# A change to a kernel

A Trainium2 kernel in raw Bass. Each change is traced through the code before it is run; then its result is given, and at the end why.

## The inputs

The reference program's inputs, by name, type and shape:

~~~text
x: float32 [256, 512]
src: int32 [8192]
dst: int32 [8192]
edge_attr_512: float32 [8192, 512]
node_vec1: float32 [256, 1]
L0_gnn_gcn_W: float32 [7, 512, 512]
L0_gnn_gcn_b: float32 [7, 512]
L0_gnn_norm_g: float32 [7, 512]
L0_gnn_norm_b: float32 [7, 512]
L0_gnn_vn_emb: float32 [512]
L0_gnn_vn_W1: float32 [6, 512, 512]
L0_gnn_vn_b1: float32 [6, 512]
L0_gnn_vn_g: float32 [6, 512]
L0_gnn_vn_beta: float32 [6, 512]
L0_gnn_vn_W2: float32 [6, 512, 512]
L0_gnn_vn_b2: float32 [6, 512]
L1_gnn_f_w1: float32 [64, 16]
L1_gnn_f_b1: float32 [16]
L1_gnn_f_w2: float32 [16, 16]
L1_gnn_f_b2: float32 [16]
L1_gnn_s1_w: float32 [4, 16, 512]
L1_gnn_s1_b: float32 [4, 512]
L1_gnn_b1_w: float32 [4, 16, 512]
L1_gnn_b1_b: float32 [4, 512]
L1_gnn_wq: float32 [4, 512, 512]
L1_gnn_bq: float32 [4, 512]
L1_gnn_wk: float32 [4, 512, 512]
L1_gnn_bk: float32 [4, 512]
L1_gnn_wv: float32 [4, 512, 512]
L1_gnn_bv: float32 [4, 512]
L1_gnn_wo: float32 [4, 512, 512]
L1_gnn_bo: float32 [4, 512]
L1_gnn_s2_w: float32 [4, 16, 512]
L1_gnn_s2_b: float32 [4, 512]
L1_gnn_b2_w: float32 [4, 16, 512]
L1_gnn_b2_b: float32 [4, 512]
L1_gnn_m_w1: float32 [4, 512, 512]
L1_gnn_m_b1: float32 [4, 512]
L1_gnn_m_w2: float32 [4, 512, 512]
L1_gnn_m_b2: float32 [4, 512]
L2_gnn_wc: float32 [512, 512]
L2_gnn_wn: float32 [512, 512]
L2_gnn_bias: float32 [512]
L3_gnn_path_coeffs: float32 [64]
L3_gnn_path_indices: int32 [64, 3]
~~~

## The kernel

This version passes the check below. Parts that the changes do not touch are left out, as marked.

~~~python
from contextlib import ExitStack
import concourse.bass as bass
import concourse.mybir as mybir
import numpy as np
F32 = mybir.dt.float32
BF16 = mybir.dt.bfloat16
I32 = mybir.dt.int32
ALU = mybir.AluOpType
ACT = mybir.ActivationFunctionType
AX = mybir.AxisListType
P = 128
N = 256
NT = N // P
D = 512
# ... lines 15 to 17 left out
LAYERS = 7
# ... lines 19 to 21 left out
NF = 32
NC = 16
# ... lines 24 to 43 left out
SUMS_AT = 3
ZERO_CUT = (2, 8)
HOT = 8
LINKS = 28
FILL_L1_IN, FILL_L3 = (11, 6), 8
TURNED = 8
BY_PE = 5
BY_ACT = 3
HALFWAY = 5
INDEG = 5
FILL_FIRST = 6
LN_EPS = 1e-5
# ... lines 56 to 62 stand in the diff
DEN_SHIFT = float(40 * np.log(2.0))
DEN_TINY = float(2.0 ** -60)
TWO_PI = 2 * np.pi
PI_A = 6.28125
PI_B = float(np.floor((TWO_PI - PI_A) * 2 ** 24) / 2 ** 24)
PI_C = float(TWO_PI - PI_A - PI_B)
ROUND = 12582912.0
PI_CLIP = 3.1415925
COL_A = [("norm_g", LAYERS), ("norm_b", LAYERS), ("vn_emb", 1), ("vn_g", LAYERS - 1), ("vn_beta", LAYERS - 1)]
COL_B = [("vn_b1", LAYERS - 1), ("vn_b2", LAYERS - 1), ("bq", BLOCKS), ("bk", BLOCKS), ("m_b1", BLOCKS)]
def column_table():
    at, col = {}, 0
# ... lines 75 to 80 left out
TR_L2 = LAYERS
VN_OUT = 2
class Steps:
    def __init__(self, eng, sem):
        self.eng, self.sem, self.base, self.n = eng, sem, 0, 0
    def link(self, ins):
        self.mark(ins)
        self.await_marked()
# ... lines 89 to 91 left out
    def await_marked(self):
        self.eng.wait_ge(self.sem, self.base + self.n)
    def enter(self, it, per):
        self.outer, self.start, self.per = self.base, self.base + self.n, per
        self.base, self.n = it * per + self.start, 0
    def leave(self, times):
        assert self.n == self.per, self.n
        self.base, self.n = self.start, self.per * times
def gnn_stack_kernel(nc, A, out):
    COL, NCOL_A, NCOL_B = column_table()
    ctx = ExitStack()
    with ctx:
        def sb(name, shape, dt=F32):
            return ctx.enter_context(nc.sbuf_tensor(name, shape, dt))
        def sem(name):
            return ctx.enter_context(nc.semaphore(name))
        PS = ctx.enter_context(nc.psum_tensor("PS", [P, 8, 512], F32))
# ... lines 109 to 118 left out
        def region(k, n=1):
            return R[:, 1024 * k:1024 * (k + n)]
# ... lines 121 to 128 left out
        hv = as_c(region(0))
        ind = region(1)[:, 0:N]
        md = as_c(region(2))
        ex = as_t(region(3))
        mex = as_t(region(4))
        rec = as_c(region(5))
        z = as_c(region(6))
        gb = region(8, 2).rearrange("p (k n) -> p k n", k=4)
        qT = as_c(region(0))
        kT = as_c(region(1))
        v = as_t(region(2))
        prob = region(3, 2).rearrange("p (t h n) -> p t h n", t=NT, h=HEADS)
        probT = region(5, 2).rearrange("p (t h n) -> p t h n", t=NT, h=HEADS)
        oT = as_c(region(7))
        mT = as_c(region(0))
        tail = sb("tail", [P, 8 * D])
        brow = tail[:, 0:4 * D]
        tabw = tail[:, 4 * D:6 * D].rearrange("q (i d) -> q i d", i=2)
# ... lines 147 to 156 left out
        dst_i = region(2)[:, 0:ET].bitcast(I32)
        src_i = sb("src_i", [P, ET], I32)
        src_f, src_n = (region(2)[:, i * ET:(i + 1) * ET] for i in (2, 3))
# ... lines 160 to 164 left out
        hot_s = region(0).bitcast(BF16).rearrange("p (k n) -> p k n", k=HOT)
        hot_d = region(1).bitcast(BF16).rearrange("p (k n) -> p k n", k=HOT)
# ... lines 167 to 178 left out
        zero, ln_tiny, den_shift, one, ln_eps = (consts[:, i:i + 1] for i in range(5))
# ... lines 180 to 189 left out
        vmv = sb("vmv", [P, 2])
        vvar = sb("vvar", [P, 2])
        scrap = region(5)[:, 0:CT * P].rearrange("p (c n) -> p c n", c=CT)
        hmax = sb("hmax", [P, CT])
        vraw = sb("vraw", [P, CT])
        hmax_b = sb("hmax_b", [P, CT])
        vmax = sb("vmax", [P, CT])
        mmax = sb("mmax", [P, CT])
        floor = sb("floor", [P, CT])
        shift = sb("shift", [P, CT])
        smax = sb("smax", [P, NT * HEADS])
# ... lines 201 to 212 stand in the diff
        ce = region(7)[0:NC, 3 * N:4 * N]
        condT = spare[:, 0:N]
        pick = spare[:, 2 * N:2 * N + NT * BY_PE * P].rearrange("p (t e) -> p t e", t=NT)
        src_first = sb("src_first", [P, BY_PE])
        def strip(g):
            return slice(32 * g, 32 * g + NC + 2)
        b1_rows = spare[0:1, N + 256:N + 256 + (LAYERS - 1) * D]
        path = sb("path", [1, PATHS * 3], I32)
        set_path = sb("set_path", [1, SETS * 4], I32)
        path_raw = sb("path_raw", [1, PATHS * 3], I32)
        coef = sb("coef", [P, PATHS])
        x_in, edges_in, par_in, gb_in = map(sem, ["x_in", "edges_in", "par_in", "gb_in"])
        noise_in, path_in = map(sem, ["noise_in", "path_in"])
# ... lines 226 to 233 left out
        zeroed, consts_set, edges_f, hot_ready, src_squared, src_hot, hot_used, cnt_set, cntT_done, cntT_set = map(
            sem, ["zeroed", "consts_set", "edges_f", "hot_ready", "src_squared", "src_hot", "hot_used", "cnt_set",
                  "cntT_done", "cntT_set"])
        par_turned, cols_set = map(sem, ["par_turned", "cols_set"])
        angle_set, emb_set, cond_a, cond_z, cond_e, cond_s, cond_b, cond_set = map(
            sem, ["angle_set", "emb_set", "cond_a", "cond_z", "cond_e", "cond_s", "cond_b", "cond_set"])
        st_set, ln_var, ln_est, ln_out, tr_done, yT_done = map(
            sem, ["st_set", "ln_var", "ln_est", "ln_out", "tr_done", "yT_done"])
        bias_added = sem("bias_added")
        dve_step, act_step, pool_step = sem("dve_step"), sem("act_step"), sem("pool_step")
        b1_in, hT_ready, hv_set, vn_hidden, vn_var, vn_est, vn_act, vn_half, vn_set = map(
            sem, ["b1_in", "hT_ready", "hv_set", "vn_hidden", "vn_var", "vn_est", "vn_act", "vn_half", "vn_set"])
# ... lines 246 to 248 left out
        tab_done, tab_ones, y_ready, yT_ready, q_done, k_done, v_done, q_ready, k_ready, v_ready = map(
            sem, ["tab_done", "tab_ones", "y_ready", "yT_ready", "q_done", "k_done", "v_done", "q_ready", "k_ready",
# ... lines 251 to 280 left out
        def _(sp):
            def load_w(i, weight, bias):
                sp.dma_start(wbuf[i], rows(weight)).then_inc(w_in[i], 16)
                if bias is not None:
                    sp.dma_start(bias_of(i), spread(one_row(bias))).then_inc(w_in[i], 16)
            def spread(row):
                return row.to_broadcast([P, D])
            def load_tab(i, b):
                ws, bs, wb, bb = [("s1_w", "s1_b", "b1_w", "b1_b"), ("s2_w", "s2_b", "b2_w", "b2_b")][i]
                for g in range(4):
                    weight, bias = ((ws, bs), (wb, bb))[g // 2]
                    sp.dma_start(tabw[32 * g:32 * g + NC, i, :], A["L1_gnn_" + weight][b, :, :]).then_inc(tabw_in[i], 16)
                    sp.dma_start(tabw[32 * g + NC:32 * g + NC + 1, i, :],
# ... lines 294 to 301 stand in the diff
            sp.dma_start(x[:], nodes(A["x"])).then_inc(x_in, 16)
            for tile, names in ((par_a, COL_A), (par_b, COL_B)):
                r = 0
                for name, n in names:
                    full = ("L1_gnn_" if name in ("bq", "bk", "m_b1") else "L0_gnn_") + name
                    a = A[full]
                    a = a.rearrange("(c p) -> c p", p=P) if n == 1 else a.rearrange("l (c p) -> (l c) p", p=P)
                    sp.dma_start(tile[r:r + CT * n, :], a).then_inc(par_in, 16)
                    r += CT * n
            sp.dma_start(path_raw[:], A["L3_gnn_path_indices"].rearrange("(a k) c -> a (k c)", a=1)).then_inc(path_in, 16)
            sp.dma_start(coef[:], one_row(A["L3_gnn_path_coeffs"]).to_broadcast([P, PATHS])).then_inc(path_in, 16)
            load_w(0, A["L0_gnn_gcn_W"][0], A["L0_gnn_gcn_b"][0])
            load_w(1, A["L0_gnn_vn_W1"][0], None)
            load_w(2, A["L0_gnn_vn_W2"][0], None)
            sp.dma_start(b1_rows, A["L0_gnn_vn_b1"].rearrange("(a l) d -> a (l d)", a=1)).then_inc(b1_in, 16)
            for k, name in enumerate(("norm_g", "norm_b")):
                sp.dma_start(gb[:, k, :], A["L0_gnn_" + name][LAYERS - 1:LAYERS, :].to_broadcast([P, D])).then_inc(gb_in, 16)
# ... lines 319 to 327 stand in the diff
                    if g and at:
                        sp.wait_ge(x2_in[g], 16 * (at // PIECE))
                    sp.dma_start(part[EDGE_AT[g]][:, at:at + PIECE, :], rows_of[:, START[g] + at:START[g] + at + PIECE, :]
                                 ).then_inc(x2_in[g], 16)
            edge_group(0)
            def conv_weights(l):
                sp.wait_ge(conv_done, l * 2)
                sp.wait_ge(bias_added, l)
                sp.dma_start(wbuf[0], rows(A["L0_gnn_gcn_W"][bass.ds(l, 1)].rearrange("a k n -> (a k) n"))).then_inc(w_in[0], 16)
                sp.dma_start(bias_of(0), spread(A["L0_gnn_gcn_b"][bass.ds(l, 1), :])).then_inc(w_in[0], 16)
            with sp.Fori(1, LAYERS - 1) as l:
                conv_weights(l)
                sp.wait_ge(vn_hidden, l)
                sp.dma_start(wbuf[1], rows(A["L0_gnn_vn_W1"][bass.ds(l, 1)].rearrange("a k n -> (a k) n"))).then_inc(w_in[1], 16)
# ... lines 342 to 347 stand in the diff
            load_w(2, A["L1_gnn_m_w2"][0], A["L1_gnn_m_b2"][0])
            sp.wait_ge(conv_done, 2 * LAYERS)
            sp.wait_ge(bias_added, LAYERS)
            load_w(0, A["L1_gnn_wo"][0], A["L1_gnn_bo"][0])
            def w_at(name, b):
                return rows(A["L1_gnn_" + name][bass.ds(b, 1)].rearrange("a k n -> (a k) n"))
            with sp.Fori(0, BLOCKS - 1) as b:
                sp.wait_ge(tab_done, b * 8 + 4)
                load_tab(0, b + 1)
                sp.wait_ge(q_done, b * 2 + 2)
                sp.dma_start(wbuf[3], w_at("wq", b + 1)).then_inc(w_in[3], 16)
# ... lines 359 to 363 left out
                sp.dma_start(bias_of(5), spread(A["L1_gnn_bv"][bass.ds(b + 1, 1), :])).then_inc(w_in[5], 16)
                sp.wait_ge(tab_done, b * 8 + 8)
                load_tab(1, b + 1)
                sp.wait_ge(proj_done, b * 2 + 2)
                sp.dma_start(wbuf[0], w_at("wo", b + 1)).then_inc(w_in[0], 16)
                sp.wait_ge(bias_added, b * 2 + (LAYERS + 1))
                sp.dma_start(bias_of(0), spread(A["L1_gnn_bo"][bass.ds(b + 1, 1), :])).then_inc(w_in[0], 16)
# ... lines 371 to 374 left out
                sp.wait_ge(bias_added, b * 2 + (LAYERS + 2))
                sp.dma_start(bias_of(2), spread(A["L1_gnn_m_b2"][bass.ds(b + 1, 1), :])).then_inc(w_in[2], 16)
            sp.wait_ge(q_done, 2 * BLOCKS)
            load_w(3, A["L2_gnn_wn"], None)
            sp.wait_ge(v_done, 2 * BLOCKS)
            sp.wait_ge(v_ready, 2 * BLOCKS)
            load_w(5, A["L2_gnn_wc"], A["L2_gnn_bias"])
# ... lines 382 to 395 left out
        def _(pool):
            pool.memset(ident[:], 0.0).then_inc(zeroed, 1)
            pool.memset(ones[:], 1.0).then_inc(consts_set, 1)
            pool.memset(consts[:, 0:1], 0.0).then_inc(consts_set, 1)
            pool.memset(consts[:, 1:2], DEN_TINY).then_inc(consts_set, 1)
            pool.memset(consts[:, 2:3], DEN_SHIFT).then_inc(consts_set, 1)
            pool.memset(one, 1.0).then_inc(consts_set, 1)
            pool.memset(minus_half[:], -0.5).then_inc(consts_set, 1)
            pool.memset(ln_eps, LN_EPS).then_inc(consts_set, 1)
            pool.memset(condT[:], 1.0).then_inc(consts_set, 1)
            pool.iota(iota_f[:], pattern=[[1, N]], base=0, channel_multiplier=0,
                      allow_small_or_imprecise_dtypes=True).then_inc(consts_set, 1)
            pool.iota(iota_b[:], pattern=[[1, N]], base=0, channel_multiplier=0,
# ... lines 409 to 420 stand in the diff
                               pattern=[[-1, P]], channel_multiplier=1).then_inc(consts_set, 1)
# ... lines 422 to 443 stand in the diff
                    pool.tensor_tensor(into[:, t:t + 1], of[:, t:t + 1], minus_half[:, t:t + 1], ALU.pow).then_inc(ln_est, 1)
            inverse_root(0)
            with pool.Fori(1, LAYERS) as l:
# ... lines 447 to 452 stand in the diff
                inverse_root(k + LN_BLOCK)
            inverse_root(LN_L2)
            def zero_sums(g):
                pool.memset(part[SUM_AT[g]][:, ZERO_CUT[1]:SIZES[g], :], 0.0).then_inc(acc_zero, 1)
            def fetch_sources(g):
                for j in range(BY_PE if g == 0 else 0, SIZES[g]):
                    tile = START[g] + j
                    pool.indirect_dma_start(out=part[SOURCE_AT[g]][:, j, :], out_offset=None, in_=h_rows,
                                            in_offset=bass.IndirectOffsetOnAxis(ap=src_i[:, tile:tile + 1], axis=0)
                                            ).then_inc(x1_in[g], 16)
            pool.wait_ge(alpha_done, 2)
# ... lines 464 to 478 left out
        def _(act):
# ... lines 480 to 484 left out
            def hot_turn(i, first):
                for k in range(HOT - BY_ACT, HOT):
                    if not first:
                        act.wait_ge(hot_used, i * HOT + (k + 1 - HOT))
                    act.activation(hot_s[:, k, :], iota_f[:], ACT.Square,
                                   bias=src_n[:, bass.ds(i * HOT + k, 1)]).then_inc(src_squared, 1)
                for k in range(HOT - BY_ACT, HOT):
                    n = k + 1 - (HOT - BY_ACT)
                    act.wait_ge(src_squared, i * BY_ACT + n)
                    act.activation(hot_s[:, k, :], hot_s[:, k, :], ACT.Relu, bias=one, scale=-1.0).then_inc(src_hot, 1)
            act.preload_act_table_set("natural_log_exp_and_others")
            act.wait_ge(consts_set, CONSTS)
            act.wait_ge(edges_f, 5)
            hot_turn(0, True)
# ... lines 499 to 505 stand in the diff
                    for c in (2 * b, 2 * b + 1):
                        if first:
                            act.activation(hT[:, c, :], chunks(0)[:, c, :], ACT.Relu, bias=zero).then_inc(hT_ready, 1)
                        else:
                            act.activation(hT[:, c, :], chunks(0)[:, c, :], ACT.Relu,
                                           bias=cols[:, bass.ds(l * CT + (COL["norm_b"] - CT + c), 1)],
                                           scale=cols[:, bass.ds(l * CT + (COL["norm_g"] - CT + c), 1)],
                                           accum_out=hsum[:, c:c + 1]).then_inc(hT_ready, 1)
                if first:
                    act.wait_ge(cond_z, 1)
                    act.activation(ce, cz, ACT.Exp, bias=zero[0:NC, :], scale=-1.0).then_inc(cond_e, 1)
                for b in range(2):
                    act.wait_ge(mdT_done, l * 2 + (b + 1))
                    act.activation(ex[:, :, b * N:(b + 1) * N], halves(row_bank(odd)), ACT.Exp, bias=zero).then_inc(ex_ready, 1)
                    if b == 0:
                        for c in range(CT):
                            act.wait_ge(vn_set, l * 2 + (c // 2 + 1))
                            act.wait_ge(hT_ready, l * CT + CT)
                            ins = act.activation(hv[:, c, :], hT[:, c, :], ACT.Identity, bias=vn[:, c:c + 1])
                            if c % 2:
                                ins.then_inc(hv_set, 1)
                for b in range(2):
                    act.wait_ge(den_done, l * 2 + (b + 1))
                    steps.link(act.activation(rec[:, 2 * b:2 * b + 2, :], chunks(0)[:, 2 * b:2 * b + 2, :], ACT.Ln,
                                              bias=ln_tiny, scale=DEN_SCALE))
                    act.activation(rec[:, 2 * b:2 * b + 2, :], rec[:, 2 * b:2 * b + 2, :], ACT.Exp, bias=den_shift,
# ... lines 532 to 535 left out
            for g in range(4):
                act.activation(condT[32 * g:32 * g + NC, :], PS[0:NC, row_bank(0), 0:N], ACT.Identity, bias=fb[:, 1:2]).then_inc(cond_set, 1)
            with act.Fori(0, (LAYERS - 1) // 2) as i:
# ... lines 539 to 541 left out
            steps.leave((LAYERS - 1) // 2)
            def y_turned(k, bank):
                for t in range(NT):
                    act.wait_ge(yT_done, k * 2 + (t + 1))
                    for some in (slice(0, 2), slice(2, CT)):
                        act.activation(hT[:, some, t * P:(t + 1) * P], turned_tile(bank + t)[:, some, :],
                                       ACT.Copy).then_inc(yT_ready, 1)
            def block1(b, last):
                y_turned(b * 2, 2)
                for hd in range(HEADS):
                    act.wait_ge(q_done, b * 2 + (hd // 2 + 1))
                    act.activation(qT[:, hd, :], chunks(0)[:, hd, :], ACT.Identity,
                                   bias=cols[:, bass.ds(b * CT + (COL["bq"] + hd), 1)]).then_inc(q_ready, 1)
                for t in range(NT):
                    act.wait_ge(smax_ready, b * 2 + (t + 1))
                    for hd in range(HEADS):
                        k = t * HEADS + hd
                        act.activation(prob[:, t, hd, :], prob[:, t, hd, :], ACT.Exp,
                                       bias=nmax[:, k:k + 1]).then_inc(exp_ready, 1)
# ... lines 561 to 568 left out
                for c in range(CT):
                    act.wait_ge(up_done, b * 2 + 1)
                    act.activation(mT[:, c, 0:P], turned_tile(2)[:, c, :], ACT.Relu,
                                   bias=cols[:, bass.ds(b * CT + (COL["m_b1"] + c), 1)]).then_inc(up_act, 1)
# ... lines 573 to 575 left out
            for t in range(NT):
                act.wait_ge(tr_done, TR_L2 * 2 + (t + 1))
                act.activation(hT[:, :, t * P:(t + 1) * P], turned_tile(t), ACT.Relu, bias=zero).then_inc(yT_ready, 1)
# ... lines 579 to 581 left out
            def hot(g, j):
                tile = START[g] + j
                act.activation(hotd(j), iota_f[:], ACT.Square, bias=dst_n[:, tile:tile + 1]).then_inc(hot_squared, 1)
                act.wait_ge(hot_squared, tile + 1)
                act.activation(hotd(j), hotd(j), ACT.Relu, bias=one, scale=-1.0).then_inc(hotd_ready, 1)
            def zero_sums(g):
                cut = part[SUM_AT[g]][:, ZERO_CUT[0]:ZERO_CUT[1], :].rearrange("p j d -> p (j d)")
                act.activation(cut, zero.to_broadcast([P, (ZERO_CUT[1] - ZERO_CUT[0]) * D]), ACT.Copy).then_inc(acc_zero, 1)
# ... lines 590 to 604 left out
        def _(pe):
            def mm(o, lhsT, rhs, start, stop):
                return pe.matmul(o, lhsT, rhs, start=start, stop=stop)
# ... lines 608 to 610 left out
                    if k >= HOT - BY_ACT:
                        pe.wait_ge(src_hot, i * BY_ACT + (k + 1 - (HOT - BY_ACT)))
                    for s in range(NT):
                        ins = pe.matmul(PS[:, 2 + s, 0:N], hot_s[:, k, s * P:(s + 1) * P], hot_d[:, k, :],
                                        start=False, stop=True, skip_group_check=True)
                    ins.then_inc(hot_used, 1)
            with pe.Fori(0, HALFWAY) as i:
                count(i)
            pe.wait_ge(consts_set, CONSTS)
            pe.wait_ge(par_in, 16 * (len(COL_A) + len(COL_B)))
            pe.transpose(PS[:, 0, 0:NCOL_A], par_a, ident[0:NCOL_A, 0:NCOL_A]).then_inc(par_turned, 1)
# ... lines 622 to 630 stand in the diff
                    for c in range(CT):
                        ins = pe.transpose(chunks(0)[:, c, t * P:(t + 1) * P], xn[:, t, c * P:(c + 1) * P], ident[:])
                        if t == NT - 1 and c % 2:
                            ins.then_inc(tr_done, 1)
            def dense(bank, inT, i, done, ready, value):
                for t in range(NT):
                    for c in range(CT):
                        if t == 0 and c % 2 == 0 and ready is not None:
                            pe.wait_ge(ready, value + (c // 2 + 1))
                        ins = mm(PS[:, bank + t, :], inT[:, c, t * P:(t + 1) * P], wbuf[i][:, c, :], c == 0, c == CT - 1)
                    ins.then_inc(done, 1)
            def dense_T(bank, i, inT, done, ready, value):
                for o in range(CT):
                    for c in range(CT):
                        if o == 0 and c % 2 == 0 and ready is not None:
                            pe.wait_ge(ready, value + (c // 2 + 1))
                        ins = mm(chunks(bank)[:, o, :], wbuf[i][:, c, o * P:(o + 1) * P], inT[:, c, :], c == 0, c == CT - 1)
                    if o % 2:
                        ins.then_inc(done, 1)
            def column(col, c):
                return col[:, c:c + 1].to_broadcast([P, P])
            def vn_row_bias(l, odd):
                pe.wait_ge(b1_in, 16)
                mm(PS[:, row_bank(odd), :], ones[0:1, :], b1_rows[:, bass.ds(l * D - D, D)], True, False)
            def vn_row_part(l, odd, lo, hi):
                pe.wait_ge(w_in[1], l * 16)
                pe.wait_ge(vn_set, l * 2 - 1 if hi <= 2 else l * 2)
                for c in range(lo, hi):
                    mm(PS[:, row_bank(odd), :], column(vn, c), wbuf[1][:, c, :], False, False)
            def keep_busy(bank, n):
                for _ in range(n):
                    mm(PS[:, bank, 0:N], ident[:], iota_f[:], True, True)
            def layer0(l, odd, first, last):
# ... lines 664 to 666 left out
                if first:
                    keep_busy(4, FILL_FIRST)
                    pe.wait_ge(cnt_set, NT)
                    for s in range(NT):
                        ins = mm(PS[:, INDEG, 0:N], ones[:], cnt[:, s, :], s == 0, s == NT - 1)
                    ins.then_inc(indeg_done, 1)
                if not first:
                    for c in range(CT):
                        pe.wait_ge(hT_ready, l * CT + (c + 1))
                        ins = mm(PS[:, row_bank(odd), :], column(hsum, c), wbuf[1][:, c, :], False, c == CT - 1)
# ... lines 677 to 679 left out
                if not first:
                    pe.wait_ge(w_in[2], l * 16)
                    pe.wait_ge(vn_act, l)
                    for b in range(2):
                        for c in range(CT):
                            ins = mm(PS[:, VN_OUT + b, 0:N], column(vhid, c), wbuf[2][:, c, b * N:(b + 1) * N],
# ... lines 686 to 696 left out
                def gather(bank, val, ready, done, b):
                    pe.wait_ge(ready, l * 2 + (b + 1))
                    for c in (2 * b, 2 * b + 1):
                        for t in range(NT):
                            ins = mm(chunks(bank)[:, c, :], val[:, t, c * P:(c + 1) * P], cnt[:, t, :], t == 0, t == NT - 1)
# ... lines 702 to 710 left out
                if first:
                    pe.wait_ge(cond_s, 1)
                    mm(PS[0:NC, row_bank(0), 0:N], fw2[:], cz, True, True).then_inc(cond_b, 1)
                pe.wait_ge(w_in[0], l * 32 + 32)
                for b in range(2):
                    pe.wait_ge(z_ready, l * 2 + (b + 1))
                    for t in range(NT):
                        for c in (2 * b, 2 * b + 1):
                            ins = mm(PS[:, 4 + t, :], z[:, c, t * P:(t + 1) * P], wbuf[0][:, c, :], c == 0, c == CT - 1)
# ... lines 720 to 724 left out
            with pe.Fori(0, (LAYERS - 3) // 2) as i:
                layer0(i * 2 + 1, 1, False, False)
                layer0(i * 2 + 2, 0, False, False)
            layer0(LAYERS - 2, 1, False, False)
            layer0(LAYERS - 1, 0, False, True)
            def table(i, b, t):
                pe.wait_ge(tabw_in[i], b * 128 + 128)
                for part in range(2):
                    j = 2 * part + t
                    mm(PS[:, 4 + j, :], condT[strip(j), t * P:(t + 1) * P], tabw[strip(j), i, :], True, True).then_inc(tab_done, 1)
# ... lines 735 to 739 left out
            def up_tile(t, ready):
                for o in range(CT):
                    for c in range(CT):
                        if o == 0 and c % 2 == 0:
                            pe.wait_ge(yT_ready, ready + c // 2)
                        ins = mm(turned_tile(2 + t)[:, o, :], wbuf[1][:, c, o * P:(o + 1) * P],
                                 hT[:, c, t * P:(t + 1) * P], c == 0, c == CT - 1)
                ins.then_inc(up_done, 1)
            def block1(b, last):
                turn_y(b * 2, 2, 0)
                pe.wait_ge(w_in[5], b * 32 + 32)
                for c in range(CT):
                    if c % 2 == 0:
                        pe.wait_ge(yT_ready, b * TURNED + (c // 2 + 1))
                    ins = mm(PS[:, 6, :], hT[:, c, 0:P], wbuf[5][:, c, :], c == 0, c == CT - 1)
# ... lines 755 to 761 left out
                for t in range(NT):
                    for hd in range(HEADS):
                        if t == 0:
                            pe.wait_ge(k_ready, b * 4 + (hd + 1))
                        ins = mm(chunks(2 * t)[:, hd, :], qT[:, hd, t * P:(t + 1) * P], kT[:, hd, :], True, True)
# ... lines 767 to 769 left out
                for c in range(CT):
                    ins = mm(PS[:, 1, :], hT[:, c, P:2 * P], wbuf[5][:, c, :], c == 0, c == CT - 1)
# ... lines 772 to 782 left out
                for hd in range(HEADS):
# ... lines 784 to 786 left out
                    for dt in range(NT):
                        ins = mm(chunks(0)[:, hd, :], v[:, dt, hd * P:(hd + 1) * P], probT[:, dt, hd, :],
# ... lines 789 to 792 left out
                pe.wait_ge(w_in[0], b * 32 + (LAYERS + 1) * 32)
# ... lines 794 to 796 left out
                pe.wait_ge(w_in[1], b * 16 + LAYERS * 16)
# ... lines 798 to 802 left out
                if last:
# ... lines 804 to 808 left out
                    for j in range(BY_PE):
                        ins = mm(PS[:, 6 + j // 4, j % 4 * P:(j % 4 + 1) * P], src_first[:, j:j + 1].to_broadcast([P, P]),
# ... lines 811 to 814 left out
                pe.wait_ge(w_in[2], b * 32 + ((LAYERS - 1) * 16 + 32))
                for t in range(NT):
                    pe.wait_ge(up_dve if t else up_act, b * 4 + 4)
                    for c in range(CT):
                        ins = mm(PS[:, t, :], mT[:, c, t * P:(t + 1) * P], wbuf[2][:, c, :], c == 0, c == CT - 1)
# ... lines 820 to 833 left out
            def dense_tile(bank, i, t, done):
                pe.wait_ge(yT_ready, TURNED * BLOCKS + (t + 1))
                for c in range(CT):
                    ins = mm(PS[:, bank + t, :], hT[:, c, t * P:(t + 1) * P], wbuf[i][:, c, :], c == 0, c == CT - 1)
# ... lines 838 to 848 left out
            for s in range(NT):
                for t in range(NT):
                    ins = mm(PS[:, 6 + s, :], cntT[:, t, s * P:(s + 1) * P], v[:, t, :], t == 0, t == NT - 1)
# ... lines 852 to 855 left out
            for j in range(BY_PE):
                for t in range(NT):
                    ins = mm(PS[:, 2 + j, :], pick[:, t, j * P:(j + 1) * P], h[:, t, :], t == 0, t == NT - 1)
# ... lines 859 to 895 left out
        def _(dve):
# ... lines 897 to 904 left out
            def aggregate(n, t):
# ... lines 906 to 908 left out
                dve.tensor_scalar(var[:, t:t + 1], mv[:, t, 1:2], LN_EPS, None, ALU.add).then_inc(ln_var, 1)
# ... lines 910 to 919 left out
            def normalise(n, t, inp):
                dve.wait_ge(ln_est, n * 2 + (t + 1))
                dve.tensor_scalar(xn[:, t, :], inp[:, t, :], mv[:, t, 0:1], rstd[:, t:t + 1],
                                  ALU.subtract, ALU.mult).then_inc(ln_out, 1)
            def residual(t, bank, done, value, to):
                dve.wait_ge(done, value + (t + 1))
                link(dve.tensor_tensor(to[:, t, :], PS[:, bank + t, :], to[:, t, :], ALU.add))
                stats(t, to).then_inc(st_set, 1)
            def add_bias(i, to):
                for t in range(NT):
                    ins = dve.tensor_tensor(to[:, t, :], to[:, t, :], bias_of(i), ALU.add)
# ... lines 931 to 934 left out
            dve.tensor_scalar(dst_n[:], dst_i[:], -1.0, None, ALU.mult).then_inc(edges_f, 1)
            dve.tensor_scalar(src_n[:], src_i[:], -1.0, None, ALU.mult).then_inc(edges_f, 1)
            dve.memset(PS[:, 2:4, :], 0.0).then_inc(edges_f, 1)
            dve.wait_ge(edges_f, 5)
            dve.wait_ge(consts_set, CONSTS)
# ... lines 940 to 966 left out
            link(dve.tensor_scalar(path[:], path_raw[:], EXT, None, ALU.mult))
            link(dve.tensor_copy(set_path[:].rearrange("a (k q) -> a k q", q=4),
                                 path[:].rearrange("a (k r c) -> a k r c", r=BLOCK_ROWS, c=3)[:, :, 0:4, 2]))
            def set_coefs():
                coef_of = coef[:].rearrange("p (s r) -> p s r", r=BLOCK_ROWS)
                for q in range(4):
                    quarter = slice(EXT * q, EXT * (q + 1))
                    ins = dve.tensor_copy(setcoef[quarter, :], coef_of[quarter, :, q])
                ins.then_inc(setcoef_set, 1)
            def own_columns(bank, into, first, n):
                for k in range(n):
                    c = first + k
# ... lines 979 to 985 stand in the diff
                    normalise_tiles(l, h)
                dve.wait_ge(hT_ready, l * CT + CT)
                def par(name, at=0, n=CT):
                    return cols[:, bass.ds(l * CT + (COL[name] - CT + at), n)]
                link(dve.tensor_reduce(hmax[:], hT[:], AX.X, ALU.max))
                if first:
                    dve.tensor_copy(vn[:], cols[:, COL["vn_emb"]:COL["vn_emb"] + CT]).then_inc(vn_set, 2)
                    dve.wait_ge(vn_set, 2)
                else:
                    link(dve.tensor_tensor(hmax_b[:], hmax[:], par("vn_b2"), ALU.add))
                    dve.wait_ge(vn_hidden, l)
# ... lines 997 to 999 left out
                    dve.tensor_scalar(vvar[:, 0:1], vmv[:, 1:2], LN_EPS, None, ALU.add).then_inc(vn_var, 1)
                    link(own_columns(row_bank(odd), vcen, 0, CT))
                    link(dve.scalar_tensor_tensor(out=vcen[:], in0=vcen[:], scalar=vmv[:, 0:1], in1=par("vn_g"),
                                                  op0=ALU.subtract, op1=ALU.mult))
                    dve.wait_ge(vn_est, l)
                    link(dve.scalar_tensor_tensor(out=vhid[:], in0=vcen[:], scalar=vvar[:, 1:2], in1=par("vn_beta"),
                                                  op0=ALU.mult, op1=ALU.add))
                    dve.tensor_scalar(vhid[:], vhid[:], 0.0, None, ALU.max).then_inc(vn_act, 1)
                for b in range(2):
                    two = slice(2 * b, 2 * b + 2)
                    if first:
                        link(dve.tensor_tensor(vmax[:, two], hmax[:, two], vn[:, two], ALU.add))
                    else:
                        dve.wait_ge(vn_half, l * 2 + (b - 1))
                        link(own_columns(VN_OUT + b, vraw, 2 * b, 2))
                        dve.tensor_tensor(vn[:, two], vraw[:, two], par("vn_b2", 2 * b, 2), ALU.add).then_inc(vn_set, 1)
                        link(dve.tensor_tensor(vmax[:, two], vraw[:, two], hmax_b[:, two], ALU.add))
                    link(dve.tensor_scalar(floor[:, two], vmax[:, two], -1.0, 0.0, ALU.mult, ALU.min))
                    dve.wait_ge(vn_set, l * 2 + (b + 1))
                    link(dve.tensor_tensor(shift[:, two], vn[:, two], floor[:, two], ALU.add))
                    for c in (2 * b, 2 * b + 1):
                        ins = dve.tensor_scalar(md[:, c, :], hT[:, c, :], shift[:, c:c + 1], floor[:, c:c + 1],
                                                ALU.add, ALU.max)
                    ins.then_inc(md_ready, 1)
                link(dve.tensor_scalar(mmax[:], floor[:], -1.0, MSG_EPS, ALU.mult, ALU.add))
                def message(b):
                    half = slice(b * N, (b + 1) * N)
                    dve.wait_ge(mdT_done, l * 2 + (b + 1))
                    dve.wait_ge(ex_ready, l * 2 + (b + 1))
                    dve.tensor_tensor(mex[:, :, half], halves(row_bank(odd)), ex[:, :, half], ALU.mult).then_inc(mex_ready, 1)
                def offset(b):
                    dve.wait_ge(hv_set, l * 2 + (b + 1))
                    for c in (2 * b, 2 * b + 1):
                        ins = dve.scalar_tensor_tensor(out=hv[:, c, :], in0=ind, scalar=mmax[:, c:c + 1], in1=hv[:, c, :],
                                                       op0=ALU.mult, op1=ALU.add)
                    link(ins)
                def aggregated(b):
                    two = slice(2 * b, 2 * b + 2)
                    dve.wait_ge(rec_est, l * 2 + (b + 1))
                    link(dve.tensor_tensor(z[:, two, :], chunks(0)[:, two, :], rec[:, two, :], ALU.mult))
                    link(dve.scalar_tensor_tensor(out=z[:, two, :], in0=z[:, two, :], scalar=-2.0,
                                                  in1=rec[:, two, :], op0=ALU.add, op1=ALU.mult))
                    dve.wait_ge(num_done, l * 2 + (b + 1))
                    link(dve.tensor_tensor(z[:, two, :], chunks(2)[:, two, :], z[:, two, :], ALU.mult))
                    dve.tensor_tensor(z[:, two, :], hv[:, two, :], z[:, two, :], ALU.subtract).then_inc(z_ready, 1)
                if first:
# ... lines 1046 to 1049 left out
                    link(dve.tensor_scalar(ce, ce, 1.0, None, ALU.add))
                    link(dve.reciprocal(ce, ce))
                    dve.tensor_tensor(cz, cz, ce, ALU.mult).then_inc(cond_s, 1)
# ... lines 1053 to 1058 left out
                if first:
                    dve.wait_ge(gb_in, 32)
                    for t in range(NT):
                        ins = dve.tensor_tensor(x[:, t, :], x[:, t, :], gb[:, 1, :], ALU.add)
                    link(ins)
                    link(dve.tensor_scalar(mask[:], cnt[:], 0.0, MASKED, ALU.is_equal, ALU.mult))
                    link(dve.tensor_reduce(outdeg[:], cnt[:], AX.X, ALU.add))
                    link(dve.reciprocal(outrec[:], outdeg[:]))
                    dve.wait_ge(w_in[0], 32)
                    for t in range(NT):
                        dve.wait_ge(conv_done, t + 1)
                        ins = dve.tensor_tensor(h[:, t, :], PS[:, 4 + t, :], bias_of(0), ALU.add)
# ... lines 1071 to 1084 left out
            with dve.Fori(0, (LAYERS - 1) // 2) as i:
# ... lines 1086 to 1088 left out
            steps.leave((LAYERS - 1) // 2)
            for t in range(NT):
                link(dve.scalar_tensor_tensor(out=xn[:, t, :], in0=h[:, t, :], scalar=mv[:, t, 0:1],
                                              in1=gb[:, 0, :], op0=ALU.subtract, op1=ALU.mult))
            for t in range(NT):
                dve.wait_ge(ln_est, LN_L0_LAST * 2 + (t + 1))
                link(dve.scalar_tensor_tensor(out=x[:, t, :], in0=xn[:, t, :], scalar=rstd[:, t:t + 1],
                                              in1=x[:, t, :], op0=ALU.mult, op1=ALU.add))
                stats(t, x).then_inc(st_set, 1)
            for t in range(NT):
                dve.wait_ge(st_set, LN_L1_IN * 2 + (t + 1))
                link(dve.bn_aggr(mv[:, t, :], st[:, t, :]))
                dve.tensor_scalar(var_in[:, t:t + 1], mv[:, t, 1:2], LN_EPS, None, ALU.add).then_inc(ln_var, 1)
                link(dve.tensor_scalar(h[:, t, :], x[:, t, :], mv[:, t, 0:1], 0.0, ALU.subtract, ALU.max))
                stats(t, h).then_inc(st_set, 1)
            def first_var(t):
                dve.wait_ge(st_set, LN_BLOCK * 2 + (t + 1))
                link(dve.bn_aggr(mv[:, t, :], st[:, t, :]))
                dve.scalar_tensor_tensor(out=var[:, t:t + 1], in0=var_in[:, t:t + 1], scalar=ln_eps,
                                         in1=mv[:, t, 1:2], op0=ALU.mult, op1=ALU.add).then_inc(ln_var, 1)
            def cond_norm(k, t, variance=None):
# ... lines 1110 to 1114 left out
                link(dve.scalar_tensor_tensor(out=xn[:, t, :], in0=h[:, t, :], scalar=mv[:, t, 0:1],
                                              in1=PS[:, 4 + t, :], op0=ALU.subtract, op1=ALU.mult))
                dve.wait_ge(ln_est, (k + LN_BLOCK) * 2 + (t + 1))
                dve.wait_ge(tab_done, k * 4 + (2 * t + 2))
                dve.scalar_tensor_tensor(out=xn[:, t, :], in0=xn[:, t, :], scalar=rstd[:, t:t + 1],
                                         in1=PS[:, 6 + t, :], op0=ALU.mult, op1=ALU.add).then_inc(y_ready, 1)
            def block1(b, last):
                dve.wait_ge(w_in[0], b * 32 + (LAYERS + 1) * 32)
# ... lines 1123 to 1126 left out
                dve.tensor_tensor(v[:, 0, :], PS[:, 6, :], bias_of(5), ALU.add).then_inc(v_ready, 1)
                for hd in range(HEADS):
                    dve.wait_ge(k_done, b * 2 + (hd // 2 + 1))
                    dve.tensor_scalar(kT[:, hd, :], chunks(4)[:, hd, :], cols[:, bass.ds(b * CT + (COL["bk"] + hd), 1)],
                                      None, ALU.add).then_inc(k_ready, 1)
                for t in range(NT):
                    for hd in range(HEADS):
# ... lines 1134 to 1137 left out
                        ins = dve.tensor_tensor_reduce(out=prob[:, t, hd, :], in0=chunks(2 * t)[:, hd, :],
                                                       in1=mask[:, t, :], scale=float(DH) ** -0.5, scalar=-3e38,
                                                       op0=ALU.add, op1=ALU.max, accum_out=smax[:, k:k + 1])
                    link(ins)
                    four = slice(t * HEADS, (t + 1) * HEADS)
                    dve.tensor_scalar(nmax[:, four], smax[:, four], -1.0, None, ALU.mult).then_inc(smax_ready, 1)
                for t in range(NT):
                    four = slice(t * HEADS, (t + 1) * HEADS)
                    for hd in range(HEADS):
                        k = t * HEADS + hd
                        dve.wait_ge(exp_ready, b * 8 + (k + 1))
                        ins = dve.tensor_tensor_reduce(out=prob[:, t, hd, :], in0=prob[:, t, hd, :],
                                                       in1=cnt[:, t, :], scale=1.0, scalar=0.0,
                                                       op0=ALU.mult, op1=ALU.add, accum_out=den[:, k:k + 1])
# ... lines 1152 to 1154 left out
                    for hd in range(HEADS):
                        k = t * HEADS + hd
                        dve.tensor_scalar(prob[:, t, hd, :], prob[:, t, hd, :], rden[:, k:k + 1], None,
                                          ALU.mult).then_inc(p_ready, 1)
                    if t == 0:
                        dve.wait_ge(v_done, b * 2 + 2)
                        dve.tensor_tensor(v[:, 1, :], PS[:, 1, :], bias_of(5), ALU.add).then_inc(v_ready, 1)
# ... lines 1162 to 1164 left out
                dve.wait_ge(bias_added, b * 2 + (LAYERS + 1))
# ... lines 1166 to 1168 left out
                dve.wait_ge(w_in[2], b * 32 + ((LAYERS - 1) * 16 + 32))
                carry()
                add_bias(2, h)
                dve.wait_ge(bias_added, b * 2 + (LAYERS + 2))
                if last:
                    link(dve.tensor_tensor(x[:], x[:], h[:], ALU.add))
                    set_coefs()
                    dve.tensor_copy(src_first[:], src_i[:, 0:BY_PE]).then_inc(src_first_set, 1)
                for c in range(CT):
                    dve.wait_ge(up_done, b * 2 + 2)
                    dve.tensor_scalar(mT[:, c, P:2 * P], turned_tile(3)[:, c, :],
                                      cols[:, bass.ds(b * CT + (COL["m_b1"] + c), 1)], 0.0, ALU.add, ALU.max
# ... lines 1181 to 1198 left out
            for t in range(NT):
                dve.wait_ge(ln_est, LN_L1_IN * 2 + (t + 1))
                ins = dve.tensor_scalar(h[:, t, :], h[:, t, :], rstd_in[:, t:t + 1], None, ALU.mult)
# ... lines 1202 to 1210 left out
            dve.wait_ge(bias_added, LAYERS + 2 * BLOCKS + 1)
            for t in range(NT):
                dve.wait_ge(alpha_done, t + 1)
                ins = dve.tensor_tensor(x[:, t, :], PS[:, 4 + t, :], x[:, t, :], ALU.add)
            link(ins)
            for t in range(NT):
                dve.wait_ge(gamma_done, t + 1)
                link(dve.scalar_tensor_tensor(out=x[:, t, :], in0=PS[:, 6 + t, :], scalar=outrec[:, t:t + 1],
                                              in1=x[:, t, :], op0=ALU.mult, op1=ALU.add))
                stats(t, x).then_inc(st_set, 1)
            for t in range(NT):
                aggregate(LN_L3, t)
                link(dve.tensor_scalar(xn[:, t, :], x[:, t, :], mv[:, t, 0:1], 0.0, ALU.subtract, ALU.max))
            for t in range(NT):
                dve.wait_ge(ln_est, LN_L3 * 2 + (t + 1))
                dve.tensor_scalar(h[:, t, :], xn[:, t, :], rstd[:, t:t + 1], None, ALU.mult).then_inc(h_ready, 1)
# ... lines 1227 to 1245 left out
            for g in range(GROUPS):
# ... lines 1247 to 1252 left out
                def product(row, slot, tiles, i1, i2):
                    dve.scalar_tensor_tensor(
                        out=prod[:, slot, tiles, :], in0=xs[:, tiles, bass.ds(i1, EXT)], scalar=coef[:, row:row + 1],
                        in1=xe[:, tiles, bass.ds(i2, EXT)], op0=ALU.mult, op1=ALU.mult).then_inc(path_step, 1)
                    step[0] += 1
                    product_at[slot] = step[0]
                def add_product(slot, tiles, i3):
                    o = sums[:, tiles, bass.ds(i3, EXT)]
                    dve.tensor_tensor(o, o, prod[:, slot, tiles, :], ALU.add)._wait_ge(
# ... lines 1262 to 1264 left out
                def set_rows(k, rows):
# ... lines 1266 to 1268 left out
                    for q, (i1, i2, _) in enumerate(rows[0:4]):
                        ins = dve.tensor_tensor(prods[at % 2][:, 0:n, q * EXT:(q + 1) * EXT],
                                                xs[:, :, bass.ds(i1, EXT)], xe[:, :, bass.ds(i2, EXT)], ALU.mult)
# ... lines 1272 to 1280 left out
                every = slice(0, n)
# ... lines 1282 to 1305 left out
                for tiles in (slice(0, SPLIT_TILE), slice(SPLIT_TILE, n)):
# ... lines 1307 to 1316 left out
            for at, k in enumerate(OUT_ORDER):
                dve.wait_ge(sums_turned, max(at + 1, (2, 2, 4, 4)[at] if at < 4 else 0))
                turned = set_bank(k).rearrange("p (t c) -> p t c", t=NT)
                for q in range(4):
                    o = x[:, :, bass.ds(bounded(set_regs[4 * k + q]), EXT)]
                    link(dve.tensor_tensor(o, o, turned[:, :, q * EXT:(q + 1) * EXT], ALU.add))
            for t in range(NT):
                dve.wait_ge(tile_summed, ET)
                dve.tensor_tensor(x[:, t, :], PS[:, t, :], x[:, t, :], ALU.add).then_inc(final, 1)
# ... lines 1326 to 1342 left out
~~~

## The check

Each version is built for the chip and then run in the instruction-level simulator with its race detector on. The run must end, and the outputs must be finite and agree with the reference within bounds. A version can fail by a data race, a semaphore race, a deadlock, NaN or inf, wrong values, a read of memory that it has not written, or a refusal by the build. The simulator fills memory that was never written with NaN and refuses most reads of bytes that still belong to an earlier tile.

## Change 1, to the kernel above

~~~diff
--- before.py
+++ after.py
@@ -56,7 +56,7 @@
 MSG_EPS = 1e-7
 AHEAD = 2
 OUT_ORDER = [0, 2, 3, 1, 4, 5, 6, 7]
-CONSTS = 18
+CONSTS = 24
 MASKED = -1e30
 TINY = 1e-30
 DEN_SCALE = float(2.0 ** 40)
@@ -201,12 +201,11 @@
         nmax = sb("nmax", [P, NT * HEADS])
         den = sb("den", [P, NT * HEADS])
         rden = sb("rden", [P, NT * HEADS])
-        emb = region(7)[0:2 * NF, 0:N]
-        turns = region(7)[0:2 * NF, N:2 * N]
-        turn_part = region(7)[0:2 * NF, 2 * N:3 * N]
-        freq = sb("freq", [2 * NF, 4])
-        freq_i = sb("freq_i", [2 * NF, 1], I32)
-        fw1 = sb("fw1", [2 * NF, NC])
+        emb = region(7)[:, 0:P]
+        turns = region(7)[:, N:N + P]
+        freq = sb("freq", [P, 4])
+        freq_i = sb("freq_i", [P, 1], I32)
+        fw1 = sb("fw1", [P, NC])
         fw2 = sb("fw2", [NC, NC])
         fb = sb("fb", [NC, 2])
         cz = region(7)[0:NC, 2 * N:3 * N]
@@ -294,8 +293,11 @@
                                  A["L1_gnn_" + bias][bass.ds(b, 1), :]).then_inc(tabw_in[i], 16)
             sp.dma_start(src_i[:], A["src"].rearrange("(p t) -> p t", t=ET)).then_inc(edges_in, 16)
             sp.dma_start(dst_i[:], A["dst"].rearrange("(p t) -> p t", t=ET)).then_inc(edges_in, 16)
-            sp.dma_start(emb, A["node_vec1"].rearrange("n a -> a n").to_broadcast([2 * NF, N])).then_inc(noise_in, 16)
-            sp.dma_start(fw1[:], A["L1_gnn_f_w1"]).then_inc(noise_in, 16)
+            for t in range(NT):
+                both = slice(t * 2 * NF, (t + 1) * 2 * NF)
+                sp.dma_start(emb[both, :], A["node_vec1"].rearrange("n a -> a n")[:, t * P:(t + 1) * P].to_broadcast([2 * NF, P])
+                             ).then_inc(noise_in, 16)
+                sp.dma_start(fw1[both, :], A["L1_gnn_f_w1"]).then_inc(noise_in, 16)
             sp.dma_start(fw2[:], A["L1_gnn_f_w2"]).then_inc(noise_in, 16)
             sp.dma_start(fb[:, 0:1], A["L1_gnn_f_b1"].rearrange("(n a) -> n a", a=1)).then_inc(noise_in, 16)
             sp.dma_start(fb[:, 1:2], A["L1_gnn_f_b2"].rearrange("(n a) -> n a", a=1)).then_inc(noise_in, 16)
@@ -319,9 +321,6 @@
             load_w(5, A["L1_gnn_wv"][0], A["L1_gnn_bv"][0])
             load_w(3, A["L1_gnn_wq"][0], None)
             load_w(4, A["L1_gnn_wk"][0], None)
-            sp.wait_ge(tab_ones, 2)
-            load_tab(0, 0)
-            load_tab(1, 0)
             def edge_group(g):
                 rows_of = A["edge_attr_512"].rearrange("(p t) d -> p t d", t=ET)
                 for at in range(0, SIZES[g], PIECE):
@@ -342,6 +341,9 @@
                 sp.wait_ge(vn_half, l * 2)
                 sp.dma_start(wbuf[2], rows(A["L0_gnn_vn_W2"][bass.ds(l, 1)].rearrange("a k n -> (a k) n"))).then_inc(w_in[2], 16)
             conv_weights(LAYERS - 1)
+            sp.wait_ge(tab_ones, 2)
+            load_tab(0, 0)
+            load_tab(1, 0)
             sp.wait_ge(vn_hidden, LAYERS - 1)
             load_w(1, A["L1_gnn_m_w1"][0], None)
             sp.wait_ge(vn_half, (LAYERS - 1) * 2)
@@ -409,12 +411,12 @@
                       allow_small_or_imprecise_dtypes=True).then_inc(consts_set, 1)
             pool.iota(iota_p[:], pattern=[[P, NT]], base=0, channel_multiplier=1,
                       allow_small_or_imprecise_dtypes=True).then_inc(consts_set, 1)
-            for k in range(2):
-                half = slice(NF * k, NF * (k + 1))
+            for k in range(4):
+                rows_k = slice(NF * k, NF * (k + 1))
                 pool.wait_ge(consts_set, 11 + 3 * k)
-                pool.iota(freq_i[half, :], pattern=[[0, 1]], base=1, channel_multiplier=1).then_inc(consts_set, 1)
-                pool.memset(freq[half, 1:2], 0.25 * k).then_inc(consts_set, 1)
-                pool.memset(freq[half, 2:3], float(np.pi / 2) * k).then_inc(consts_set, 1)
+                pool.iota(freq_i[rows_k, :], pattern=[[0, 1]], base=1, channel_multiplier=1).then_inc(consts_set, 1)
+                pool.memset(freq[rows_k, 1:2], 0.25 * (k % 2)).then_inc(consts_set, 1)
+                pool.memset(freq[rows_k, 2:3], float(np.pi / 2) * (k % 2)).then_inc(consts_set, 1)
             pool.wait_ge(zeroed, 1)
             pool.wait_ge(consts_set, CONSTS - 1)
             pool.affine_select(out=ident[:], in_=ident[:], compare_op=ALU.not_equal, fill=1.0, base=0,
@@ -422,22 +424,15 @@
             steps = Steps(pool, pool_step)
             link = steps.link
             pool.wait_ge(consts_set, CONSTS)
-            pool.wait_ge(noise_in, 16 * 5)
+            pool.wait_ge(noise_in, 16 * 7)
             link(pool.tensor_scalar(freq[:, 0:1], freq_i[:], float(np.float32(TWO_PI / 16)), None, ALU.mult))
             link(pool.tensor_scalar(emb, emb, freq[:, 0:1], None, ALU.mult))
             link(pool.tensor_scalar(turns, emb, float(1 / TWO_PI), freq[:, 1:2], ALU.mult, ALU.add))
-            link(pool.tensor_scalar(turns, turns, ROUND, None, ALU.add))
-            link(pool.tensor_scalar(turns, turns, -ROUND, None, ALU.add))
+            link(pool.tensor_scalar(turns, turns, ROUND, -ROUND, ALU.add, ALU.add))
             for third in (PI_A, PI_B, PI_C):
-                link(pool.tensor_scalar(turn_part, turns, third, None, ALU.mult))
-                link(pool.tensor_tensor(emb, emb, turn_part, ALU.subtract))
+                link(pool.scalar_tensor_tensor(out=emb, in0=turns, scalar=-third, in1=emb, op0=ALU.mult, op1=ALU.add))
             link(pool.tensor_scalar(turns, emb, freq[:, 2:3], PI_CLIP, ALU.add, ALU.min))
             pool.tensor_scalar(turns, turns, -PI_CLIP, None, ALU.max).then_inc(angle_set, 1)
-            pool.wait_ge(angle_set, 1)
-            pool.memset(tabw[0:2 * 32, :, :], 1.0).then_inc(tab_ones, 1)
-            pool.wait_ge(tab_ones, 1)
-            pool.memset(tabw[2 * 32:4 * 32, :, :], 0.0).then_inc(tab_ones, 1)
-            pool.wait_ge(tab_ones, 2)
             def inverse_root(n, of=var, into=rstd):
                 for t in range(NT):
                     pool.wait_ge(ln_var, n * 2 + (t + 1))
@@ -447,6 +442,12 @@
                 inverse_root(l)
                 pool.wait_ge(vn_var, l)
                 pool.tensor_tensor(vvar[:, 1:2], vvar[:, 0:1], minus_half[:, 0:1], ALU.pow).then_inc(vn_est, 1)
+            pool.wait_ge(ln_est, 2 * LAYERS)
+            pool.wait_ge(vn_est, LAYERS - 1)
+            pool.memset(tabw[0:2 * 32, :, :], 1.0).then_inc(tab_ones, 1)
+            pool.wait_ge(tab_ones, 1)
+            pool.memset(tabw[2 * 32:4 * 32, :, :], 0.0).then_inc(tab_ones, 1)
+            pool.wait_ge(tab_ones, 2)
             inverse_root(LN_L0_LAST)
             inverse_root(LN_L1_IN, var_in, rstd_in)
             with pool.Fori(0, 2 * BLOCKS) as k:
@@ -499,7 +500,7 @@
             with act.Fori(1, ET // HOT) as i:
                 hot_turn(i, False)
             act.wait_ge(angle_set, 1)
-            act.activation(emb, turns, ACT.Sin, bias=zero[0:2 * NF, :]).then_inc(emb_set, 1)
+            act.activation(emb, turns, ACT.Sin, bias=zero).then_inc(emb_set, 1)
             act.preload_act_table_set("natural_log_exp_and_others")
             def layer0(l, odd, first):
                 for b in turned(l):
@@ -622,9 +623,11 @@
             pe.transpose(PS[:, 1, 0:NCOL_B], par_b, ident[0:NCOL_B, 0:NCOL_B]).then_inc(par_turned, 1)
             with pe.Fori(HALFWAY, ET // HOT) as i:
                 count(i)
-            pe.wait_ge(noise_in, 16 * 5)
+            pe.wait_ge(noise_in, 16 * 7)
             pe.wait_ge(emb_set, 1)
-            mm(PS[0:NC, 6, 0:N], fw1[:], emb, True, True).then_inc(cond_a, 1)
+            for t in range(NT):
+                both = slice(t * 2 * NF, (t + 1) * 2 * NF)
+                mm(PS[0:NC, 6, t * P:(t + 1) * P], fw1[both, :], emb[both, :], True, True).then_inc(cond_a, 1)
             def turn(tr, ready, value):
                 for t in range(NT):
                     pe.wait_ge(ready, value + (t + 1))
@@ -979,7 +982,7 @@
                     ins = dve.tensor_tensor_reduce(out=scrap[:, c, :], in0=PS[:, bank, k * P:(k + 1) * P], in1=ident[:],
                                                    scale=1.0, scalar=0.0, op0=ALU.mult, op1=ALU.add, accum_out=into[:, c:c + 1])
                 return ins
-            dve.wait_ge(cond_a, 1)
+            dve.wait_ge(cond_a, NT)
             dve.tensor_scalar(cz, PS[0:NC, 6, 0:N], fb[:, 0:1], None, ALU.add).then_inc(cond_z, 1)
             def layer0(l, odd, first):
                 if not first:
~~~

### Trace

1. The hunks, in order.
 - `CONSTS` goes from 18 to 24.
 - `emb` and `turns` become [128,128] views of region 7. `turn_part` goes. `freq`, `freq_i` and `fw1` get 128 partitions.
 - On the SP queue, two loads into `emb` and `fw1` become four, one pair per 64-partition half, on `noise_in`.
 - The `tab_ones` wait and both `load_tab` calls move from before `edge_group(0)` to after `conv_weights(LAYERS - 1)`.
 - Pool fills four 32-row groups of `freq` and `freq_i`, on `consts_set`.
 - Pool's angle chain is shortened: a fused round, and `scalar_tensor_tensor` in place of a multiply and a subtract. The `angle_set` wait and the `tabw` memsets leave this place.
 - The memsets reappear after Pool's layer loop, behind `ln_est` and `vn_est` waits.
 - The Sin activation covers 128 partitions.
 - PE replaces one matmul into PSUM bank 6 by two, each incrementing `cond_a`.
 - DVE waits for `cond_a` at `NT`.

2. Does the `consts_set` count reach its waits? The printed increments before the loop are `ones`, three `consts` columns, `one`, `minus_half`, `ln_eps` and `condT`, then three iotas: 11. The loop waits at 11, 14, 17 and 20 and adds 3 each, ending at 23. `CONSTS - 1` is 23, and `affine_select` makes 24. Every other waiter uses `CONSTS`, so the count is exact.

3. Are the new rows right? For k=0, rows 0 to 31 get 1..32 with phase 0. For k=1, rows 32 to 63 get 1..32 with phase 0.25 and pi/2. For k=2 and 3, `k % 2` repeats these at rows 64 to 127. This is the old 64-row pattern twice. The starts 0, 32, 64 and 96 match 32-row pieces, and all of `freq` columns 0 to 2 is written before use.

4. Is `noise_in` counted right? Two pairs plus `fw2` and two `fb` columns give seven DMAs, 112. Pool and PE both wait for `16 * 7`, the full total, so no partial count can satisfy them. For t=0 the source is nodes 0 to 127 broadcast to partitions 0 to 63; for t=1, nodes 128 to 255 to partitions 64 to 127. Both halves of `emb` and of `fw1` are loaded before any read.

5. Do the region 7 views collide? `emb` takes columns 0 to 127, `turns` 256 to 383, `cz` 512 to 767 and `ce` 768 to 1023. They are disjoint. The change newly occupies partitions 64 to 127 of region 7. The printed alias is `oT`, which belongs to the later blocks. Some region definitions are left out.

6. Does Pool's chain keep its meaning and order? Adding `ROUND` and then `-ROUND` rounds at the first stage if that stage gives fp32. The fused line computes `turns * -third + emb`, the old subtraction with the sign moved. All operands are SBUF, so Pool may reach them. Each op goes through `link`, which waits on its own completion, so no Q7 core reads behind another. The Trainium skill does not say whether Pool has this exact three-operand form; a small doubt about the build remains.

7. Does dropping `pool.wait_ge(angle_set, 1)` leave a hazard? Act still waits for `angle_set` before it reads `turns` and writes `emb`. Pool's last reader of `emb` was linked before the final op. The next printed Pool work touches `var`, `rstd`, `vvar` and `tabw`. This closes. The activation's `zero` is `consts[:, 0:1]`, [128,1], which agrees with 128 partitions.

8. Can the moved `tab_ones` wait deadlock? SP waits for 2 after it has issued conv weights for layer 6. Pool reaches the memsets after `ln_est` 14 (two each for l=0 to 6) and `vn_est` 6 (l=1 to 6). What does layer 6 need from SP? `w_in[1]` and `w_in[2]` at 96: the first load gives 16, and the loop l=1 to 5 gives 80 more. `w_in[0]` at 224 comes from seven weight-and-bias pairs, the last being `conv_weights(6)`. All are issued before the new wait. `load_w(1, A["L1_gnn_m_w1"][0], None)` follows it, but that is block data. Pool can finish, and no cycle appears.

9. Is `tabw` written safely at the new place? The first memset covers rows 0 to 63, the second 64 to 127, and SP waits for both before `load_tab`. PE waits in `table` for `tabw_in[i]` at `b * 128 + 128`, eight DMAs per load, which is unchanged. `tabw` is the columns 4D to 6D of `tail`; no printed line reads it earlier.

10. Now the two matmuls. `mm(PS[0:NC, 6, t * P:(t + 1) * P], fw1[both, :], emb[both, :], True, True)` for t=0 uses partitions 0 to 63, so row groups 0 and 1, and writes bank 6, partitions 0 to 15, columns 0 to 127. For t=1 it uses partitions 64 to 127, row groups 2 and 3, and writes bank 6, the same partitions, columns 128 to 255.

11. Does the second `start=True` hurt the first? It clears written-bits over the bank's first quadrant, not data. Neither half is accumulated again, and DVE reads after `cond_a` reaches 2. The values survive that point.

12. Are the two writes ordered in time? Between them stands only `.then_inc(cond_a, 1)`; there is no `pe.wait_ge`. The Trainium skill's page "TensorE: Matmul & The Clock Gate" says matmuls on different row groups run concurrently, a few nanoseconds apart at the start, and "PSUM — Partial Sum Buffer" says that different row tiles must not write one bank at the same time, that disjoint columns do not help, and that software must synchronise them. In-order completion does not separate the streams: each runs for 128 columns, so the writes overlap.

13. Does another line close it? `noise_in` and `emb_set` are both awaited before the loop. The weights are small, 16 columns, and the second load may be pulled ahead because its row groups do not conflict. By contrast, `table` gives strips at 0, 32, 64 and 96 the separate banks `4 + j`. The old single matmul had one row tile. The suspicion stands: two unordered TensorE writes into bank 6, quadrant 0.

14. DVE's `dve.wait_ge(cond_a, NT)` expects 2, which the two increments give, before `cz` is read from columns 0 to 255. That part is sound.

15. Weighing. Counts, moved blocks, aliases and semaphores close. The one fault met is the pair of row-tile writes to one bank, which overlap whenever PE runs the two halves back to back. If the check tracks row tiles, it should be reported there, before any later layer. If it orders all PE writes by queue, the values are right and the version would pass. Pool's `scalar_tensor_tensor` is the lesser doubt. The forecast is a PSUM bank conflict, with real uncertainty over its detection.

Verdict before the run: it fails with a data race (chance of passing: 42 in 100).

### Result

The version was refused by the build.

~~~text
ValueError: I-330: Engine Pool is invalid for TensorScalarPtr instruction. Must be DVE. A scalar_tensor_tensor runs only on the Vector engine (DVE), and the compiler refuses the program. Use nc.vector.scalar_tensor_tensor
  line 1343, in kernel: gnn_stack_kernel(nc, args, out)
  line 397, in gnn_stack_kernel: @block.gpsimd
  line 433, in _: link(pool.scalar_tensor_tensor(out=emb, in0=turns, scalar=-third, in1=emb, op0=ALU.mult, op1=ALU.add))
~~~

## Trying a fix

The message says that Pool cannot run `scalar_tensor_tensor`, which only the Vector engine has. Step 6 doubted this form but did not settle it. Change 1 put the call in the loop over `PI_A`, `PI_B` and `PI_C`, where Pool computes `turns * -third + emb`. The build stops at that line, so nothing has run. The repair can supply the same value from Pool instructions: a `tensor_scalar` product, then a `tensor_tensor` subtraction, each linked. That needs the dropped scratch `turn_part` again, now on 128 partitions and 128 columns. The chain stays on Pool. The other printed `scalar_tensor_tensor` calls are on `dve`.

~~~diff
--- before.py
+++ after.py
@@ -204,4 +204,5 @@
         emb = region(7)[:, 0:P]
         turns = region(7)[:, N:N + P]
+        turn_part = region(7)[:, 2 * N:2 * N + P]
         freq = sb("freq", [P, 4])
         freq_i = sb("freq_i", [P, 1], I32)
@@ -431,5 +432,6 @@
             link(pool.tensor_scalar(turns, turns, ROUND, -ROUND, ALU.add, ALU.add))
             for third in (PI_A, PI_B, PI_C):
-                link(pool.scalar_tensor_tensor(out=emb, in0=turns, scalar=-third, in1=emb, op0=ALU.mult, op1=ALU.add))
+                link(pool.tensor_scalar(turn_part, turns, third, None, ALU.mult))
+                link(pool.tensor_tensor(emb, emb, turn_part, ALU.subtract))
             link(pool.tensor_scalar(turns, emb, freq[:, 2:3], PI_CLIP, ALU.add, ALU.min))
             pool.tensor_scalar(turns, turns, -PI_CLIP, None, ALU.max).then_inc(angle_set, 1)
~~~

Both instructions are forms that the passing kernel ran on Pool, so the refusal should go. `turn_part` shares bytes with `cz`, but DVE writes `cz` only after `angle_set`, `emb_set` and `cond_a`, which follow the last use of `turn_part`. The hidden risk is steps 10 to 13: two matmuls in different row groups write bank 6 with no wait between them. If the check follows row tiles, it will report that next; otherwise a pass is likely. Chance of passing: 62 in 100.

The patched version failed with a data race.

~~~text
PsumBankConflict: PSUM bank conflict (core 0): PE WRITE(PS) and the earlier PE WRITE(PS) both use PSUM bank 6, partitions 0-31, and nothing orders them: the earlier instruction is PE instruction #131 and engine PE is only synchronized with PE instructions through #114. PSUM collision: two Tensor Engine matmuls from different row tiles (stationary operands at SBUF partitions 0 and 64, tiling mode 64x32) write the same PSUM bank quadrant (partitions 0-15 and 0-15) without ordering. The PE array runs different row tiles of one tiling mode concurrently; on trn2 this is NRT error 1004 (PSUM_COLLISION) at 4 or more fp32 columns per matmul and silently wrong sums at 1-2 columns. Order the two with a semaphore wait, or put them on different banks. (neuron-cc's scheduler fences such pairs, in a pass concourse does not run; Tile serializes the accesses to each PSUM bank.)
[cut]
~~~

### A second try, on top of the first

The first try's fault is gone: the build passes, and the collision it hid now shows, the one steps 10 to 13 describe. For t=0 the stationary operand is `fw1[0:64]`, for t=1 `fw1[64:128]`: partitions 0 and 64 in the message. Both matmuls write `PS[0:NC, 6, ...]`, so bank 6, partitions 0 to 15; disjoint columns do not help. PE #131 is the earlier write, and PE is synchronised only through #114. The repair can put the first matmul's completion before the second starts. It already increments `cond_a`, so a wait for 1 supplies that. A second bank would also split the 256 columns that DVE reads at once into `cz`. The printed `table` writes its strips to separate banks `4 + j`. The message is cut after its explanation.

~~~diff
--- before.py
+++ after.py
@@ -630,4 +630,6 @@
             for t in range(NT):
                 both = slice(t * 2 * NF, (t + 1) * 2 * NF)
+                if t:
+                    pe.wait_ge(cond_a, t)
                 mm(PS[0:NC, 6, t * P:(t + 1) * P], fw1[both, :], emb[both, :], True, True).then_inc(cond_a, 1)
             def turn(tr, ready, value):
~~~

The second matmul now starts only after the first one's increment, so the two row tiles no longer meet in bank 6. The increment that the wait does not count comes after the wait, so `cond_a` has no race, and DVE still gets its count of 2. No cycle arises, because the first matmul needs nothing from the second. What remains is a later fault that this stop hid, such as an overlap of the moved `tabw` writes with left-out lines. Chance of passing: 82 in 100.

The patched version passed the check.

The run confirms both repairs together under the check; the patched version was not run on a chip. The Pool split removes the refused form, and the wait orders the two writes into bank 6, so both faults are cured with no more order than needed. Given up are the fusion of multiply and subtract in the angle chain, and the overlap of the two row-tile matmuls.

## Why change 1 failed

The rule that decides comes from the message: the instruction that `scalar_tensor_tensor` becomes exists on the Vector engine and not on Pool. Before the change, `turn_part` took the product, so the angle chain needed only `tensor_scalar` and `tensor_tensor` on Pool.

The rule of the second fault is on the Trainium skill's page "PSUM — Partial Sum Buffer": different row tiles may not write one bank at the same time, and software must order them. Before the change, a single matmul filled all 256 columns, so there was no second row tile to meet.

On a chip. The build refuses this version, so no program exists and nothing reaches a chip.

The trace in hindsight. Step 6 went wrong. It met the deciding line and left the engine's support for it as a small doubt; step 15 ranked it as the lesser. It showed only that Pool may reach SBUF operands, which does not make an instruction legal on Pool. Its sentence that each op goes through `link` is also too wide: the last op of the chain increments `angle_set` instead, and no printed Pool line reads its result. The printed code offered evidence but not the rule: each other `scalar_tensor_tensor` stands under `dve`, while the removed Pool lines did the same work with `tensor_scalar` and `tensor_tensor`. An engine refusal comes before any run, so it should have been ranked ahead of a bank conflict.

Steps 10 to 13 named a second fault rightly, and the run after the first try reported it. So the doubt in step 15 about its detection is settled: the check does follow row tiles. The verdict's data race was real, but the refusal came first.

Step 5 holds for the failing version, which has no `turn_part`. In the patched version `turn_part` shares columns with `cz`, and the chain through `angle_set`, `emb_set` and `cond_a` keeps their uses apart.

To carry over. When a change fuses two ops into one on Pool, check that the fused instruction exists on that engine; operands in a legal memory do not show it. Here `scalar_tensor_tensor` belongs to the Vector engine alone. A refusal by the build can also hide a race that shows only once it is cured.
